# Causal linear attention with rotary embedding, then a routed expert layer

A Trainium2 kernel in raw Bass, and a series of changes to it. Each change is traced through the code, then its result is given.

The kernel walks 4096 tokens in eight blocks of 512 (`NB`, `B`), each block cut into four tiles of 128 (`NT`). Every operation is added to a part (`setup`, `att` or `moe`) with an engine, a slot, an event name or `None`, and a list of waits. `close` sorts each engine's operations by slot and numbers the events, and an `att` or `moe` operation whose slot is at least `SLOTS` runs `late` stages after its block's first stage, so neighbouring blocks overlap. Eight PSUM tensors (`G`, `U`, `Y`, `FR`, `BK`) serve attention, norm, router and experts, and SBUF buffers carry results between engines. Order between engines comes from the listed waits, turned into semaphore counts per part, `late` value and engine, and from the DMA semaphores.

## The inputs

The reference program's inputs, by name, type and shape:

~~~text
L0_attn_x: float32 [1, 4096, 256]
L0_attn_w_qkv: float32 [256, 768]
L0_attn_w_out: float32 [256, 256]
L0_ffn_Wg: float32 [8, 256, 256]
L0_ffn_Wu: float32 [8, 256, 256]
L0_ffn_Wd: float32 [8, 256, 256]
L0_ffn_Wr: float32 [256, 8]
L0_ffn_temperature: float32 [1]
~~~

## The kernel

This version passes the check below. Parts that the changes do not touch are left out, as marked.

~~~python
from contextlib import ExitStack
import numpy as np
import concourse.bass as bass
from concourse import mybir
F32 = mybir.dt.float32
F32R = mybir.dt.float32r
F16 = mybir.dt.float16
BF16 = mybir.dt.bfloat16
ALU = mybir.AluOpType
ACT = mybir.ActivationFunctionType
AX = mybir.AxisListType
P = 128
N, D = 4096, 256
B = 512
NB = N // B
NT = B // P
KD = D // P
H, HD = 16, 16
HALF = HD // 2
NP = H // 2
E, I = 8, 256
KI = I // P
UNITS = E * KI
W1 = HD + 1
WV = 3 * W1
SCALE = float(HD ** -0.25)
EPS = 1e-5
ASCALE = 1.0 / 16.0
G_CENTER = 1.0 / float(np.e)
G_LOWER = 0.5 - float(np.log(4.0 / 3.0))
G_UPPER = 0.5
SLOTS = 3 * UNITS
F0, TSTEP = 4, 9
Z0 = 49
M0 = 66
LATE = (M0 + SLOTS + 4) // SLOTS
DMA = "dma"
NWB = 3
class Part:
    def __init__(self, name):
        self.name = name
        self.ops = {e: [] for e in ENGINES}
        self.number = {}
        self.count = {}
    def add(self, engine, slot, event, fn, *waits):
        if engine == "scalar_dma":
            engine, event = "scalar", DMA
        late = int(slot // SLOTS) if self.name != "setup" else 0
        self.ops[engine].append((slot, late, event, fn, waits))
    def close(self):
        for engine, ops in self.ops.items():
            ops.sort(key=lambda op: op[0])
            for _, late, event, _, _ in ops:
                if event not in (None, DMA):
                    n = self.count.get((late, engine), 0) + 1
                    self.count[late, engine] = n
                    self.number[engine, event] = late, n
ENGINES = ("tensor", "scalar", "vector", "gpsimd", "sync")
def bcast(ap, axis, n):
    ap = ap.unsqueeze(axis)
    shape = list(ap.shape)
    shape[axis] = n
    return ap.broadcast_to(shape)
def build(nc, x, xT, w_qkv, w_out, Wg, Wu, Wd, Wr, temperature, tab, outT, w_scr, x1_scr):
    ctx = ExitStack()
    def sb(name, shape, dt=F32):
        return ctx.enter_context(nc.sbuf_tensor(name, shape, dt))
    def sem(name):
        return ctx.enter_context(nc.semaphore(name))
    with ctx:
# ... lines 71 to 105 left out
        am = sb("am", [P, 2, 4 * P])
        a_p = [sb(f"a_{s}", [P, H, P], F16) for s in ("hi", "lo")]
        osb = sb("osb", [P, H, W1])
        den = sb("den", [P, H])
        rec = sb("rec", [P, H])
        onrm = sb("onrm", [P, D])
        st_d = sb("st_d", [P, NP, W1])
        st_s = sb("st_s", [P, NP, W1])
        st_r = sb("st_r", [P, NP, W1])
        st_x = sb("st_x", [P, NP, 3, W1], BF16)
        x1 = sb("x1", [P, KD, B])
        sq = sb("sq", [P, B])
        rt = sb("rt", [P, B])
        R = {n: sb(f"r_{n}", [P, NT, E]) for n in
             ("z", "th", "inh", "zone", "zone2", "dist", "e1", "fb", "w0", "eq", "c", "s1", "nd", "s2", "fw", "w", "wo")}
        R1 = {n: sb(f"q_{n}", [P, NT]) for n in ("ws", "no", "yes", "m", "ix", "m2", "ix2", "fs", "w2")}
        x2 = [sb(f"x2_{s}", [P, KD, B], F32R) for s in ("hi", "lo")]
        x1r = sb("x1r", [P, KD, B])
        wb = sb("wb", [P, NWB, B])
        hb = sb("hb", [P, 2, B])
        h_p = [sb(f"h_{s}", [P, 2, B], F32R) for s in ("hi", "lo")]
        G, U, Y0, Y1, R0, R1b, R2, R3 = (
            ctx.enter_context(nc.psum_tensor(n, [P, 512], F32))
            for n in ("gate", "up", "y0", "y1", "front0", "front1", "back0", "back1"))
        Y, FR, BK = [Y0, Y1], [R0, R1b], [R2, R3]
        dma_names = ("c_temp", "c_wr", "c_wqkv", "c_wout", "x_raw", "x_nat0", "x_nat1", "tab", "x1_out", "w_out",
                     "x1_in", "y_out") + tuple(f"wb{i}" for i in range(NWB)) + tuple(f"slab{i}" for i in range(NWB))
        carrier = sem("carrier")
        dsem = {n: sem(f"dma_{n}") for n in dma_names}
        setup, att, moe = (Part(n) for n in ("setup", "att", "moe"))
        parts = {"setup": setup, "att": att, "moe": moe}
        def at(part, engine, *event):
            return (part, engine, event, 0)
        def before(part, engine, *event):
            return (part, engine, event, 1)
        def dma(name, per_block, k, back=0):
            return ("dma", name, (per_block, k), back)
        def S(engine, *event):
            return at("setup", engine, *event)
# ... lines 145 to 147 left out
        add("sync", 0, None, lambda e, b: e.dma_start(wq_raw, w_qkv.rearrange("(k p) n -> p k n", p=P))
            .then_inc(dsem["c_wqkv"], 16))
        add("sync", 0, None, lambda e, b: e.dma_start(wo_raw, w_out.rearrange("(k p) n -> p k n", p=P))
            .then_inc(dsem["c_wout"], 16))
        add("sync", 0, None, lambda e, b: e.dma_start(wr_sb[:, :, :], Wr.rearrange("(k p) n -> p k n", p=P))
            .then_inc(dsem["c_wr"], 16))
        add("sync", 0, None, lambda e, b: e.dma_start(temp[:, :], temperature.rearrange("(a n) -> a n", a=1)
                                                      .broadcast_to([P, 1])).then_inc(dsem["c_temp"], 16))
        add("vector", 0, ("ones",), lambda e, b: e.memset(mean_w[:, :], 1.0 / D))
        add("vector", 0, ("mhalf",), lambda e, b: e.memset(mhalf[:, :], -0.5))
        add("vector", 0, ("rtemp",), lambda e, b: e.reciprocal(rtemp[:, :], temp[:, :]), ("once", "c_temp", 1, 0))
        add("vector", 0, ("rtemp2",), lambda e, b: e.tensor_scalar(rtemp[:, :], rtemp[:, :], 0.5, None, ALU.mult),
            S("vector", "rtemp"))
        add("gpsimd", 0, ("id0",), lambda e, b: e.memset(ident[:, :], 0.0))
        add("gpsimd", 0, ("mask0",), lambda e, b: e.memset(cmask[:, :], ASCALE))
        add("gpsimd", 0, ("id",), lambda e, b: e.affine_select(
            out=ident[:, :], in_=ident[:, :], compare_op=ALU.not_equal, fill=1.0, base=0,
            pattern=[[-1, P]], channel_multiplier=1), S("gpsimd", "id0"))
        add("gpsimd", 0, ("mask",), lambda e, b: e.affine_select(
            out=cmask[:, :], in_=cmask[:, :], compare_op=ALU.is_ge, fill=0.0, base=0,
            pattern=[[1, P]], channel_multiplier=-1), S("gpsimd", "mask0"))
        add("gpsimd", 0, ("iota_i",), lambda e, b: e.iota(iota_i[:, :], pattern=[[1, E]], base=0, channel_multiplier=0))
        add("vector", 0, ("iota",), lambda e, b: e.tensor_copy(iota[:, :], iota_i[:, :]), S("gpsimd", "iota_i"))
        add("vector", 0, ("id16",), lambda e, b: e.tensor_copy(ident16[:, :], ident[:, :]), S("gpsimd", "id"))
        add("vector", 0, ("z_qbd",), lambda e, b: e.memset(qbd[:, :, :, :].rearrange("p a b c -> p (a b c)"), 0.0))
        add("vector", 0, ("z_vx",), lambda e, b: e.memset(vx[:, :, :, :].rearrange("p a b c -> p (a b c)"), 0.0))
        add("vector", 0, ("one_vx",), lambda e, b: e.memset(vx[:, :, 0, HD], 1.0), S("vector", "z_vx"))
        add("vector", 0, ("z_sx",), lambda e, b: e.memset(st_x[:, :, :, :].rearrange("p a b c -> p (a b c)"), 0.0))
        add("vector", 0, ("z_rt",), lambda e, b: e.memset(rt[:, :], 0.0))
        add("vector", 0, ("z_ss",), lambda e, b: e.memset(st_s[:, :, :].rearrange("p a b -> p (a b)"), 0.0))
        def col_means(e, b):
            for k in range(KD):
                e.matmul(R0[:, :], mean_w[:, :], wq_raw[:, k, 0:2 * D], start=(k == 0), stop=(k == KD - 1))
            for k in range(KD):
                m = e.matmul(R1b[:, 0:D], mean_w[:, :], wq_raw[:, k, 2 * D:], start=(k == 0), stop=(k == KD - 1))
            return m
        add("tensor", 0, ("colmean",), col_means, S("vector", "ones"), ("once", "c_wqkv", 1, 0))
        for k in range(KD):
            add("vector", 1, ("wc", k, 0), lambda e, b, k=k: e.tensor_tensor(
                wq_raw[:, k, 0:2 * D], wq_raw[:, k, 0:2 * D], R0[:, :], ALU.subtract), S("tensor", "colmean"))
            add("vector", 1, ("wc", k, 1), lambda e, b, k=k: e.tensor_tensor(
                wq_raw[:, k, 2 * D:], wq_raw[:, k, 2 * D:], R1b[:, 0:D], ALU.subtract), S("tensor", "colmean"))
            add("scalar", 1, ("wqkv_hi", k), lambda e, b, k=k: e.activation(
                wqkv_p[0][:, k, :], wq_raw[:, k, :], ACT.Copy), S("vector", "wc", k, 0), S("vector", "wc", k, 1))
            add("vector", 2, ("wqkv_lo", k), lambda e, b, k=k: e.tensor_tensor(
                wqkv_p[1][:, k, :], wq_raw[:, k, :], wqkv_p[0][:, k, :].bitcast(F32), ALU.subtract),
                S("scalar", "wqkv_hi", k))
# ... lines 195 to 199 left out
        for n, (src, dst, ex_) in enumerate(slabs):
# ... lines 201 to 205 left out
            add("sync", slot, None, lambda e, b, raw=raw, src=src, ex_=ex_, s=s: e.dma_start(
                raw, src[ex_].rearrange("(k p) n -> p k n", p=P)).then_inc(dsem[f"slab{s}"], 16), *free)
            add("scalar", slot, ("slab_hi", n), lambda e, b, raw=raw, dst=dst, ex_=ex_: e.activation(
                dst[0][:, ex_, :, :], raw, ACT.Copy), ("once", f"slab{s}", n // NWB + 1, 0))
# ... lines 210 to 213 left out
        def A(engine, *event):
            return at("att", engine, *event)
        def Ab(engine, *event):
            return before("att", engine, *event)
        def An(engine, *event):
            return ("att", engine, event, -1)
        def M(engine, *event):
            return at("moe", engine, *event)
        def Mb(engine, *event):
            return before("moe", engine, *event)
        add = att.add
        add("sync", 0, None, lambda e, b: e.dma_start(
            xraw[:, :, :], xT[:, bass.ds(b, B)].rearrange("(k p) n -> p k n", p=P)).then_inc(dsem["x_raw"], 16),
            Ab("vector", "x1", KD - 1))
        add("sync", 0, None, lambda e, b: e.dma_start(
            tabs[:, :, :], tab[bass.ds(b, B), :].rearrange("(t p) n -> p t n", p=P)).then_inc(dsem["tab"], 16),
            Ab("vector", "cos", NT - 1), Ab("gpsimd", "sin2", NT - 1))
        for k in range(KD):
# ... lines 232 to 235 left out
        for t in range(NT):
# ... lines 237 to 239 left out
            add("sync", max(0, f - 6), None, lambda e, b, t=t, s=s: e.dma_start(
                xnat[:, s, :], x[bass.ds(b + t * P, P), :]).then_inc(dsem[f"x_nat{s}"], 16),
                (A if t >= 2 else Ab)("vector", "bn", t - 2 if t >= 2 else t + 2))
            add("vector", max(0, f - 2), ("bn", t), lambda e, b, s=s: e.bn_stats(bst[:, :], xnat[:, s, :]),
# ... lines 244 to 248 left out
            add("gpsimd", max(0, f - 2), ("rstd1", t), lambda e, b, t=t: e.tensor_tensor(
                rstd1[:, t:t + 1], ve[:, t:t + 1], mhalf[:, 0:1], ALU.pow),
                A("vector", "ve", t), Ab("scalar", "v", t), S("vector", "mhalf"))
            def qkv(e, b, tok=tok):
                n = 0
                for k in range(KD):
                    for xi, wis in ((0, (0, 1)), (1, (0,))):
                        for wi in wis:
                            lhs = xo[xi][:, k, tok]
                            first, last = n == 0, n == 3 * KD - 1
                            e.matmul(R0[:, :], lhs, wqkv_p[wi][:, k, 0:2 * D], start=first, stop=last)
                            m = e.matmul(R1b[:, 0:D], lhs, wqkv_p[wi][:, k, 2 * D:], start=first, stop=last)
                            n += 1
                return m
            prev_t = (lambda eng, *ev: A(eng, *ev, t - 1)) if t else (lambda eng, *ev: Ab(eng, *ev, NT - 1))
            add("tensor", f, ("qkv", t), qkv, A("scalar", "x_hi", KD - 1), A("vector", "x_lo", KD - 1),
                prev_t("vector", "kT"), prev_t("vector", "qT1"), prev_t("scalar", "qT0"),
                S("vector", "wqkv_lo", KD - 1), *((Ab("scalar", "th"),) if t == 1 else ()))
            add("scalar", f, ("qk", t), lambda e, b, t=t: e.activation(
                qk[:, :], R0[:, :], ACT.Copy, scale=rstd1[:, t:t + 1]),
                A("tensor", "qkv", t), A("gpsimd", "rstd1", t), prev_t("vector", "q_lo"), prev_t("gpsimd", "k_lo"))
            add("scalar", f, ("v", t), lambda e, b, t=t: e.activation(
                vs[:, :], R1b[:, 0:D], ACT.Copy, scale=rstd1[:, t:t + 1]), prev_t("gpsimd", "v3"))
            qk_h = qk[:, :].rearrange("p (h s d) -> p h s d", s=2, d=HALF)
            r2_h = rop2[:, :].rearrange("p (h s d) -> p h s d", s=2, d=HALF)
            add("vector", f + 1, ("cos", t), lambda e, b, t=t: e.tensor_tensor(
                rop[:, :].rearrange("p (h d) -> p h d", d=HALF), qk[:, :].rearrange("p (h d) -> p h d", d=HALF),
                bcast(tabs[:, t, 0:HALF], 1, 4 * H), ALU.mult),
                A("scalar", "qk", t), dma("tab", 1, 1), prev_t("scalar", "relu"), prev_t("scalar", "exp"))
            for s2, at_ in ((0, HALF), (1, 2 * HALF)):
                add("gpsimd", f + 1, ("sin" + str(s2 + 1), t), lambda e, b, t=t, s2=s2, at_=at_: e.tensor_tensor(
                    r2_h[:, :, s2, :], qk_h[:, :, 1 - s2, :], bcast(tabs[:, t, at_:at_ + HALF], 1, 2 * H), ALU.mult),
                    A("scalar", "qk", t), dma("tab", 1, 1), prev_t("vector", "phi"))
            add("vector", f + 2, ("rope", t), lambda e, b: e.tensor_tensor(rop[:, :], rop[:, :], rop2[:, :], ALU.add),
                A("vector", "cos", t), A("gpsimd", "sin1", t), A("gpsimd", "sin2", t))
# ... lines 284 to 309 left out
            def turn(e, b, dst, first):
                for p in range(NP):
                    m = e.transpose(dst[:, p, :], stack[:, first + 2 * p:first + 2 * p + 2, :, :]
                                    .rearrange("p h c d -> p (h c d)"), ident16[:, :])
                return m
            add("tensor", f + 6, ("k_T", t), lambda e, b, d=kTp: turn(e, b, d, H),
                A("scalar", "k_hi", t), A("gpsimd", "k_lo", t), A("scalar", "qk", t), S("vector", "id16"),
                *((Ab("scalar", "wt"),) if t == 1 else ()))
            add("tensor", f + 6, ("q_T", t), lambda e, b, d=qTp: turn(e, b, d, 0),
                A("scalar", "q_hi", t), A("vector", "q_lo", t), A("scalar", "v", t))
            add("vector", f + 6, ("kT", t), lambda e, b, s_=kTp: e.tensor_copy(kT[:, :, :], s_),
                A("tensor", "k_T", t), prev_t("tensor", "qk3"))
            add("scalar", f + 6, ("qT0", t), lambda e, b, s_=qTp: e.activation(qbd[0:64, :, 0, :], s_[0:64], ACT.Copy),
                A("tensor", "q_T", t), prev_t("tensor", "av1"), S("vector", "z_qbd"))
            add("vector", f + 6, ("qT1", t), lambda e, b, s_=qTp: e.tensor_copy(qbd[64:P, :, 1, :], s_[64:P]),
                A("tensor", "q_T", t), prev_t("tensor", "av1"))
            for r in range(4):
                bank, g = BK[r % 2], f + 8 + r // 2
                if r >= 2:
                    free = (A("vector", f"mask{r - 2}", t),)
                elif t:
                    free = (A("vector", "st1", t - 1), A("vector", "o_lo", t - 1))
                else:
                    free = (Ab("scalar", "lgT"), Ab("vector", "ln2", KD - 1))
                add("tensor", g, (f"qk{r}", t), lambda e, b, r=r, bank=bank: [e.matmul(
                    bank[:, 2 * P * j:2 * P * (j + 1)], kT[:, 2 * r + j, :],
                    qbd[:, 2 * r + j, :, :].rearrange("p a b -> p (a b)"), start=True, stop=True)
                    for j in range(2)][-1],
                    A("vector", "kT", t), A("vector", "qT1", t), A("scalar", "qT0", t), *free)
                add("vector", g, (f"mask{r}", t), lambda e, b, r=r, bank=bank: e.tensor_tensor(
                    am[:, r % 2, :].rearrange("p (h n) -> p h n", h=4), bank[:, :].rearrange("p (h n) -> p h n", h=4),
                    bcast(cmask[:, :], 1, 4), ALU.mult),
                    A("tensor", f"qk{r}", t), S("gpsimd", "mask"),
                    A("gpsimd", f"a_lo{r - 2}", t) if r >= 2 else prev_t("gpsimd", f"a_lo{r + 2}"))
                a4 = am[:, r % 2, :].rearrange("p (h n) -> p h n", h=4)
                add("scalar", g, (f"a_hi{r}", t), lambda e, b, r=r, a4=a4: e.activation(
                    a_p[0][:, 4 * r:4 * r + 4, :], a4, ACT.Copy),
                    A("vector", f"mask{r}", t), prev_t("tensor", "av1"))
                add("gpsimd", g, (f"a_lo{r}", t), lambda e, b, r=r, a4=a4: e.tensor_tensor(
                    a_p[1][:, 4 * r:4 * r + 4, :], a4, a_p[0][:, 4 * r:4 * r + 4, :], ALU.subtract),
                    A("scalar", f"a_hi{r}", t))
            def attend(e, b, g):
                for h in range(8 * g, 8 * g + 8):
                    o = BK[g][:, (h % 8) * WV:(h % 8 + 1) * WV]
                    e.matmul(o, qbd[:, h // 2, h % 2, :], st_x[:, h // 2, :, :].rearrange("p a b -> p (a b)"),
                             start=(h % 8 == 0), stop=False, skip_group_check=True)
                for h in range(8 * g, 8 * g + 8):
                    o = BK[g][:, (h % 8) * WV:(h % 8 + 1) * WV]
                    for a in a_p:
                        m = e.matmul(o, a[:, h, :], vx[:, h, :, :].rearrange("p a b -> p (a b)"),
                                     start=False, stop=(h % 8 == 7), skip_group_check=True)
                return m
# ... lines 362 to 370 left out
            def state(e, b):
                for p in range(NP):
                    m = e.matmul(BK[p // 4][:, (p % 4) * 2 * WV:(p % 4 + 1) * 2 * WV],
                                 stack[:, H + 2 * p:H + 2 * p + 2, :, :].rearrange("p h c d -> p (h c d)"),
                                 vx[:, 2 * p:2 * p + 2, :, :].rearrange("p h a b -> p (h a b)"),
                                 start=(p % 4 == 0), stop=(p % 4 == 3), skip_group_check=True)
                return m
# ... lines 378 to 416 left out
        def proj(e, b):
            for m_ in range(KD):
                n = 0
                for k in range(KD):
                    for wi, xi in ((0, 0), (1, 0), (0, 1)):
                        mm = e.matmul(BK[m_][:, :], wout_p[wi][:, k, m_ * P:(m_ + 1) * P], xo[xi][:, k, :],
                                      start=(n == 0), stop=(n == 3 * KD - 1))
                        n += 1
            return mm
        add("tensor", z, ("proj",), proj, A("scalar", "o_hi", NT - 1), A("vector", "o_lo", NT - 1),
            S("vector", "wout_lo"))
        for k in range(KD):
            add("vector", z, ("x1", k), lambda e, b, k=k: e.tensor_tensor(x1[:, k, :], BK[k][:, :], xraw[:, k, :], ALU.add),
                A("tensor", "proj"), Ab("scalar", "x2_hi", k), Ab("vector", "x2_lo", k))
        add("sync", z, None, lambda e, b: e.dma_start(x1_scr.rearrange("(k p) n -> p k n", p=P), x1[:, :, :])
            .then_inc(dsem["x1_out"], 16), A("vector", "x1", KD - 1), dma("x1_in", 1, 1, 1))
        add("tensor", z + 2, ("mean2",), lambda e, b: [e.matmul(
            R2[:, :], mean_w[:, :], x1[:, k, :], start=(k == 0), stop=(k == KD - 1)) for k in range(KD)][-1],
            A("vector", "x1", 0), A("vector", "x1", 1))
        for k in range(KD):
            add("vector", z + 2.5, ("xc", k), lambda e, b, k=k: e.tensor_tensor(
                x1[:, k, :], x1[:, k, :], R2[:, :], ALU.subtract), A("tensor", "mean2"), dma("x1_out", 1, 1))
            add("scalar", z + 2.5, ("sq", k), lambda e, b, k=k: e.activation(sq[:, :], x1[:, k, :], ACT.Square),
                A("vector", "xc", k), A("tensor", "var2", k - 1) if k else Ab("tensor", "v2T"))
            add("tensor", z + 4 + k, ("var2", k), lambda e, b, k=k: e.matmul(
                R3[:, :], mean_w[:, :], sq[:, :], start=(k == 0), stop=(k == KD - 1)),
                A("scalar", "sq", k), A("vector", "x1", 1))
        add("scalar", z + 5.5, ("v2r",), lambda e, b: e.activation(sq[:, :], R3[:, :], ACT.Copy),
            A("tensor", "var2", 1))
        add("tensor", z + 6.5, ("v2T",), lambda e, b: [e.transpose(
            R2[:, t * P:(t + 1) * P], sq[:, t * P:(t + 1) * P], ident[:, :]) for t in range(NT)][-1],
            A("scalar", "v2r"), A("vector", "xc", KD - 1))
        add("vector", z + 6.5, ("v2n",), lambda e, b: e.tensor_scalar(v2n[:, :], R2[:, 0::P], EPS, None, ALU.add),
            A("tensor", "v2T"))
        add("gpsimd", z + 6.5, ("r2n",), lambda e, b: e.tensor_tensor(r2n[:, :], v2n[:, :], mhalf[:, :], ALU.pow),
            A("vector", "v2n"))
        add("tensor", z + 8.5, ("rstd2",), lambda e, b: [e.transpose(
            R3[:, t * P:(t + 1) * P], r2n[:, t:t + 1].broadcast_to([P, P]), ident[:, :]) for t in range(NT)][-1],
            A("gpsimd", "r2n"))
        for k in range(KD):
            add("vector", z + 8.5, ("ln2", k), lambda e, b, k=k: e.tensor_tensor(
                x1[:, k, :], x1[:, k, :], R3[:, :], ALU.mult), A("tensor", "rstd2"))
        add("tensor", z + 10, ("logit",), lambda e, b: [e.matmul(
            R2[0:E, :], wr_sb[:, k, :], x1[:, k, :], start=(k == 0), stop=(k == KD - 1)) for k in range(KD)][-1],
            A("vector", "ln2", 0), A("vector", "ln2", 1), ("once", "c_wr", 1, 0))
        add("scalar", z + 10, ("lgT",), lambda e, b: e.activation(rt[0:E, :], R2[0:E, :], ACT.Copy),
            A("tensor", "logit"), dma("w_out", 1, 1, 1), S("vector", "z_rt"))
        add("tensor", z + 11.2, ("lg",), lambda e, b: [e.transpose(
            R1b[:, t * P:(t + 1) * P], rt[:, t * P:(t + 1) * P], ident[:, :]) for t in range(NT)][-1],
            A("scalar", "lgT"), An("vector", "qT1", 0), An("scalar", "qT0", 0))
        r_ = {n: v[:, :, :] for n, v in R.items()}
        q_ = {n: v[:, :] for n, v in R1.items()}
        lg = R1b[:, :].rearrange("p (t n) -> p t n", n=P)[:, :, 0:E]
        io = bcast(iota[:, :], 1, NT)
        V = "vector"
        steps = [
            ("scalar", "th", lambda e: e.activation(r_["th"], lg, ACT.Tanh, scale=rtemp[:, 0:1]), ()),
            (V, "inh", lambda e: e.tensor_scalar(r_["inh"], r_["th"], 0.5, 0.5, ALU.mult, ALU.add), ("th",)),
            (V, "off", lambda e: e.tensor_scalar(r_["nd"], r_["inh"], G_CENTER, None, ALU.subtract), ("inh",)),
            (V, "zone", lambda e: e.tensor_scalar(r_["zone"], r_["inh"], G_LOWER, None, ALU.is_ge), ("inh",)),
            (V, "dist", lambda e: e.scalar_tensor_tensor(
                out=r_["dist"], in0=r_["nd"], scalar=-1.0, in1=r_["nd"], op0=ALU.mult, op1=ALU.max), ("off",)),
            ("scalar", "e1", lambda e: e.activation(r_["e1"], r_["dist"], ACT.Exp, scale=-1.0 / 0.1), ("dist",)),
            ("scalar", "fb", lambda e: e.activation(r_["fb"], r_["dist"], ACT.Exp, scale=-1.0 / 0.3), ("dist",)),
            (V, "zone2", lambda e: e.scalar_tensor_tensor(
                out=r_["zone2"], in0=r_["inh"], scalar=G_UPPER, in1=r_["zone"], op0=ALU.is_le, op1=ALU.mult), ("zone",)),
            (V, "m", lambda e: e.tensor_reduce(q_["m"], r_["dist"], AX.X, ALU.min), ("dist",)),
            (V, "eq", lambda e: e.tensor_tensor(r_["eq"], r_["dist"], bcast(q_["m"], 2, E), ALU.not_equal), ("m",)),
            (V, "w0", lambda e: e.tensor_tensor(r_["w0"], r_["e1"], r_["zone2"], ALU.mult), ("e1", "zone2")),
            (V, "c", lambda e: e.scalar_tensor_tensor(
                out=r_["c"], in0=r_["eq"], scalar=99.0, in1=io, op0=ALU.mult, op1=ALU.add), ("eq",)),
            (V, "ws", lambda e: e.tensor_reduce(q_["ws"], r_["w0"], AX.X, ALU.add), ("w0",)),
            (V, "ix", lambda e: e.tensor_reduce(q_["ix"], r_["c"], AX.X, ALU.min), ("c",)),
            (V, "no", lambda e: e.tensor_scalar(q_["no"], q_["ws"], 1e-8, None, ALU.is_lt), ("ws",)),
            (V, "s1", lambda e: e.tensor_tensor(r_["s1"], io, bcast(q_["ix"], 2, E), ALU.is_equal), ("ix",)),
            (V, "yes", lambda e: e.tensor_scalar(q_["yes"], q_["ws"], 1e-8, None, ALU.is_ge), ("ws",)),
# ... lines 493 to 495 left out
            (V, "m2", lambda e: e.tensor_reduce(q_["m2"], r_["nd"], AX.X, ALU.min), ("nd",)),
            (V, "fbn", lambda e: e.tensor_tensor(r_["fw"], r_["fb"], bcast(q_["no"], 2, E), ALU.mult), ("fb", "no")),
            (V, "eq2", lambda e: e.tensor_tensor(r_["eq"], r_["nd"], bcast(q_["m2"], 2, E), ALU.not_equal), ("m2", "c")),
            (V, "c2", lambda e: e.scalar_tensor_tensor(
                out=r_["c"], in0=r_["eq"], scalar=99.0, in1=io, op0=ALU.mult, op1=ALU.add), ("eq2",)),
            (V, "ix2", lambda e: e.tensor_reduce(q_["ix2"], r_["c"], AX.X, ALU.min), ("c2",)),
            (V, "s2", lambda e: e.tensor_tensor(r_["s2"], io, bcast(q_["ix2"], 2, E), ALU.is_equal), ("ix2",)),
            (V, "s12", lambda e: e.tensor_tensor(r_["s1"], r_["s1"], r_["s2"], ALU.add), ("s2",)),
            (V, "fw", lambda e: e.tensor_tensor(r_["fw"], r_["fw"], r_["s1"], ALU.mult), ("s12", "fbn")),
            (V, "w", lambda e: e.tensor_tensor(r_["w"], r_["w0"], r_["fw"], ALU.add), ("fw", "w1")),
            (V, "w2", lambda e: e.tensor_reduce(q_["w2"], r_["w"], AX.X, ALU.add), ("w",)),
            (V, "w3", lambda e: e.tensor_scalar(q_["w2"], q_["w2"], 1e-8, 2.0, ALU.max, ALU.mult), ("w2",)),
            (V, "w4", lambda e: e.reciprocal(q_["w2"], q_["w2"]), ("w3",)),
            (V, "wo", lambda e: e.tensor_tensor(r_["wo"], r_["w"], bcast(q_["w2"], 2, E), ALU.mult), ("w4",)),
        ]
        made_by = {name: eng for eng, name, _, _ in steps}
        for n, (eng, name, fn, needs) in enumerate(steps):
            waits = [A(made_by[need], need) for need in needs]
            if name == "th":
                waits += [A("tensor", "lg"), S("vector", "rtemp2")]
            if name == "inh":
                waits += [Ab("tensor", "w_T"), S("vector", "iota")]
            add(eng, z + 11.3 + n * 0.13, (name,), lambda e, b, fn=fn: fn(e), *waits)
        add("tensor", z + 16, ("w_T",), lambda e, b: [e.transpose(
            R0[0:E, t * P:(t + 1) * P], R["wo"][:, t, :], ident[:, :]) for t in range(NT)][-1],
            A("vector", "wo"), An("scalar", "qk", 1))
        add("scalar", z + 16, ("wt",), lambda e, b: e.activation(rt[0:E, :], R0[0:E, :], ACT.Copy), A("tensor", "w_T"),
            A("tensor", "lg"))
        add("scalar_dma", z + 16, None, lambda e, b: e.dma_start(w_scr, rt[0:E, :]).then_inc(dsem["w_out"], 16),
            A("scalar", "wt"), *[dma(f"wb{i}", len(range(i, E, NWB)), len(range(i, E, NWB)), 1) for i in range(NWB)])
        for k in range(KD):
            att.add("scalar", M0 - 1.1, ("x2_hi", k), lambda e, b, k=k: e.activation(x2[0][:, k, :], x1[:, k, :], ACT.Copy),
                A("vector", "ln2", k), Mb("tensor", "up", UNITS - 1))
            att.add("vector", M0 - 1.1, ("x2_lo", k), lambda e, b, k=k: e.tensor_tensor(
                x2[1][:, k, :], x1[:, k, :], x2[0][:, k, :].bitcast(F32), ALU.subtract), A("scalar", "x2_hi", k))
        add = moe.add
        add("sync", M0 + 6, None, lambda e, b: e.dma_start(x1r[:, :, :], x1_scr.rearrange("(k p) n -> p k n", p=P))
            .then_inc(dsem["x1_in"], 16), dma("x1_out", 1, 1), dma("y_out", 1, 1, 1), S("vector", "wout_lo"))
        for e_ in range(E):
            s, n = e_ % NWB, e_ // NWB + 1
            cnt = len(range(s, E, NWB))
            if e_ < NWB:
                last_use = max(x_ for x_ in range(E) if x_ % NWB == s)
                free = [Mb("vector", "gw", 2 * last_use + 1)] + last_slabs
            else:
                free = [M("vector", "gw", 2 * (e_ - NWB) + 1)]
            add("sync", M0 + (1 if e_ < NWB else 6 * (e_ - NWB) + 9), None, lambda e, b, e_=e_, s=s: e.dma_start(
                wb[:, s, :], w_scr[e_:e_ + 1, :].broadcast_to([P, B])).then_inc(dsem[f"wb{s}"], 16),
                dma("w_out", 1, 1), *free)
        def three(e, out, w, wsel, xs, xsel, start, stop):
            todo = [(wi, xi, k) for wi, xi in ((0, 0), (1, 0), (0, 1)) for k in range(len(wsel))]
            for n, (wi, xi, k) in enumerate(todo):
                m = e.matmul(out, wsel[k](w[wi]), xsel[k](xs[xi]), start=start and n == 0,
                             stop=stop and n == len(todo) - 1, skip_group_check=not (start and stop))
            return m
        for u in range(UNITS):
# ... lines 552 to 577 left out
            def down(e, b, u=u, e_=e_, m_=m_, hs=hs):
                for wi, hi in ((0, 0), (1, 0), (0, 1)):
                    for d in range(KD):
                        mm = e.matmul(Y[d][:, :], wd_p[wi][:, e_, m_, d * P:(d + 1) * P], h_p[hi][:, hs, :],
                                      start=(u == 0 and (wi, hi) == (0, 0)),
                                      stop=(u == UNITS - 1 and hi == 1), skip_group_check=True)
                return mm
            waits = [M("scalar", "h_hi", u), M("gpsimd", "h_lo", u)]
            if u == 0:
                waits += [Mb("vector", "y", k) for k in range(KD)]
            add("tensor", M0 + 3 * (u + 1) + 2, ("down", u), down, *waits)
        for k in range(KD):
            add("vector", M0 + SLOTS + 3, ("y", k), lambda e, b, k=k: e.tensor_tensor(
                x1r[:, k, :], Y[k][:, :], x1r[:, k, :], ALU.add), M("tensor", "down", UNITS - 1), dma("x1_in", 1, 1))
        add("scalar_dma", M0 + SLOTS + 4, None, lambda e, b: e.dma_start(
            outT[:, bass.ds(b, B)].rearrange("(k p) n -> p k n", p=P), x1r[:, :, :]).then_inc(dsem["y_out"], 16),
            M("vector", "y", KD - 1))
        for part in parts.values():
            part.close()
        sems = {(part.name, late, e): sem(f"{part.name}{late}_{e}")
                for part in parts.values() for late, e in part.count}
        def emit(engine, eng, stage, first, last):
            merged = []
            for n, (name, part) in enumerate(parts.items()):
                for slot, late, event, fn, waits in part.ops[engine]:
                    if (name == "setup" and first == 0) or (name != "setup" and 0 <= first - late and last - late < NB):
                        merged.append((slot - late * SLOTS, n, name, late, event, fn, waits))
            merged.sort(key=lambda x_: x_[:2])
            seen = {}
            rows = {late: (stage - late) * B if isinstance(stage, int) else eng.snap((stage - late) * B)
                    for late in range(LATE + 1)} if engine in ("sync", "scalar") else {}
            for _, _, name, late, event, fn, waits in merged:
                b = stage - late if name != "setup" else 0
                todo = []
                for kind, producer, w_event, back in waits:
                    if isinstance(b, int) and b - back >= NB:
                        continue
# ... lines 615 to 634 left out
                for n, (sm, value) in enumerate(todo):
                    eng.wait_ge(sm, value)
                    if engine == "sync" and not isinstance(b, int) and n + 1 < len(todo):
                        eng.sem_inc(carrier, 1)
# ... lines 639 to 641 left out
        def program(engine):
            def run(eng):
                for (name, late, owner), sm in sems.items():
                    if owner == engine and name != "setup":
# ... lines 646 to 654 left out
                if engine == "sync":
                    for n in ("x1_out", "w_out", "y_out"):
                        eng.wait_ge(dsem[n], 16 * (NB + (n == "y_out")))
            return run
        block = ctx.enter_context(nc.Block())
# ... lines 660 to 664 left out
def kernel(**inputs):
# ... lines 666 to 684 left out
    args = [nc.dram_tensor(n, list(a.shape), F32, kind="ExternalInput").ap() for n, a in arrays.items()]
    args.append(nc.dram_tensor("outT", [D, N], F32, kind="ExternalOutput").ap())
    args.append(nc.dram_tensor("w_scr", [E, B], F32, kind="Internal").ap())
    args.append(nc.dram_tensor("x1_scr", [D, B], F32, kind="Internal").ap())
# ... lines 689 to 692 left out
~~~

## The check

Each version is built for the chip and then run in the instruction-level simulator with its race detector on. The run must end, and the outputs must be finite and agree with the reference within bounds. A version can fail by a data race (a PSUM bank conflict among them), a semaphore race, a deadlock, NaN or inf, wrong values, a read of memory that it has not written, or a refusal by the build. The simulator fills memory that was never written with NaN and refuses most reads of bytes that still belong to an earlier tile.

## Change 1, to the kernel above

~~~diff
--- before.py
+++ after.py
@@ -437,17 +437,17 @@
             add("vector", z + 2.5, ("xc", k), lambda e, b, k=k: e.tensor_tensor(
                 x1[:, k, :], x1[:, k, :], R2[:, :], ALU.subtract), A("tensor", "mean2"), dma("x1_out", 1, 1))
             add("scalar", z + 2.5, ("sq", k), lambda e, b, k=k: e.activation(sq[:, :], x1[:, k, :], ACT.Square),
-                A("vector", "xc", k), A("tensor", "var2", k - 1) if k else Ab("tensor", "v2T"))
-            add("tensor", z + 4 + k, ("var2", k), lambda e, b, k=k: e.matmul(
-                R3[:, :], mean_w[:, :], sq[:, :], start=(k == 0), stop=(k == KD - 1)),
+                A("vector", "xc", k), A("tensor", "var2", k - 1) if k else Ab("tensor", "var2", KD - 1))
+            add("tensor", z + 4 + k, ("var2", k), lambda e, b, k=k: [e.matmul(
+                R3[:, t:t + 1], sq[:, t * P:(t + 1) * P], mean_w[:, 0:1], start=(k == 0 and t == 0),
+                stop=(k == KD - 1 and t == NT - 1), skip_group_check=True) for t in range(NT)][-1],
                 A("scalar", "sq", k), A("vector", "x1", 1))
-        add("scalar", z + 5.5, ("v2r",), lambda e, b: e.activation(sq[:, :], R3[:, :], ACT.Copy),
-            A("tensor", "var2", 1))
-        add("tensor", z + 6.5, ("v2T",), lambda e, b: [e.transpose(
-            R2[:, t * P:(t + 1) * P], sq[:, t * P:(t + 1) * P], ident[:, :]) for t in range(NT)][-1],
-            A("scalar", "v2r"), A("vector", "xc", KD - 1))
-        add("vector", z + 6.5, ("v2n",), lambda e, b: e.tensor_scalar(v2n[:, :], R2[:, 0::P], EPS, None, ALU.add),
-            A("tensor", "v2T"))
+        add("tensor", z + 4.5, ("logit",), lambda e, b: [e.matmul(
+            R2[:, t * E:(t + 1) * E], x1[:, k, t * P:(t + 1) * P], wr_sb[:, k, :], start=(k == 0 and t == 0),
+            stop=(k == KD - 1 and t == NT - 1), skip_group_check=True) for k in range(KD) for t in range(NT)][-1],
+            A("vector", "xc", 0), A("vector", "xc", 1), ("once", "c_wr", 1, 0))
+        add("vector", z + 6.5, ("v2n",), lambda e, b: e.tensor_scalar(v2n[:, :], R3[:, 0:NT], EPS, None, ALU.add),
+            A("tensor", "var2", KD - 1))
         add("gpsimd", z + 6.5, ("r2n",), lambda e, b: e.tensor_tensor(r2n[:, :], v2n[:, :], mhalf[:, :], ALU.pow),
             A("vector", "v2n"))
         add("tensor", z + 8.5, ("rstd2",), lambda e, b: [e.transpose(
~~~

The change takes the token variance straight into columns of `R3` by using `sq` as the stationary operand, drops `v2r` and `v2T`, and adds a token-major `logit` into `R2` while the later `logit` stays. Two things are to be checked: whether the four `var2` columns accumulate correctly in `R3` under one start flag, and whether `lgT`'s wait on the twice-registered `logit` resolves to the later one.

Each `var2` issues four matmuls of the form `R3[:, t:t + 1], sq[:, t * P:(t + 1) * P], mean_w[:, 0:1]`, so 128 tokens land in one column, summed with weight 1/256. Of the eight, only `k == 0 and t == 0` starts. The Trainium skill's page "PSUM — Partial Sum Buffer" says a start clears the written bits of the whole bank in the quadrants written; later matmuls overwrite clear bits and add on set ones. With 128 rows all quadrants clear, so columns 1 to 3 overwrite at `k == 0` and all four add at `k == 1`. `logit` between them writes `R2`, another bank. `v2n` waits on `var2`, and `rstd2` refills `R3` only after `r2n`.

The two `logit` entries have slots `z + 4.5` and `z + 10`. `close` sorts by slot and then assigns `self.number[engine, event] = late, n`, so the later entry's number stays, and `lgT` waits on that. The early one starts after both `xc` reads of `R2`. Its reads of `x1` precede `ln2`, which waits on `rstd2`, later on the in-order tensor engine.

Verdict: it passes the check.

Result: the version passed the check.

## Change 2, on top of change 1

~~~diff
--- before.py
+++ after.py
@@ -115,7 +115,7 @@
         st_x = sb("st_x", [P, NP, 3, W1], BF16)
         x1 = sb("x1", [P, KD, B])
         sq = sb("sq", [P, B])
-        rt = sb("rt", [P, B])
+        rt = sb("rt", [E, B])
         R = {n: sb(f"r_{n}", [P, NT, E]) for n in
              ("z", "th", "inh", "zone", "zone2", "dist", "e1", "fb", "w0", "eq", "c", "s1", "nd", "s2", "fw", "w", "wo")}
         R1 = {n: sb(f"q_{n}", [P, NT]) for n in ("ws", "no", "yes", "m", "ix", "m2", "ix2", "fs", "w2")}
@@ -173,7 +173,6 @@
         add("vector", 0, ("z_vx",), lambda e, b: e.memset(vx[:, :, :, :].rearrange("p a b c -> p (a b c)"), 0.0))
         add("vector", 0, ("one_vx",), lambda e, b: e.memset(vx[:, :, 0, HD], 1.0), S("vector", "z_vx"))
         add("vector", 0, ("z_sx",), lambda e, b: e.memset(st_x[:, :, :, :].rearrange("p a b c -> p (a b c)"), 0.0))
-        add("vector", 0, ("z_rt",), lambda e, b: e.memset(rt[:, :], 0.0))
         add("vector", 0, ("z_ss",), lambda e, b: e.memset(st_s[:, :, :].rearrange("p a b -> p (a b)"), 0.0))
         def col_means(e, b):
             for k in range(KD):
@@ -263,7 +262,7 @@
             prev_t = (lambda eng, *ev: A(eng, *ev, t - 1)) if t else (lambda eng, *ev: Ab(eng, *ev, NT - 1))
             add("tensor", f, ("qkv", t), qkv, A("scalar", "x_hi", KD - 1), A("vector", "x_lo", KD - 1),
                 prev_t("vector", "kT"), prev_t("vector", "qT1"), prev_t("scalar", "qT0"),
-                S("vector", "wqkv_lo", KD - 1), *((Ab("scalar", "th"),) if t == 1 else ()))
+                S("vector", "wqkv_lo", KD - 1))
             add("scalar", f, ("qk", t), lambda e, b, t=t: e.activation(
                 qk[:, :], R0[:, :], ACT.Copy, scale=rstd1[:, t:t + 1]),
                 A("tensor", "qkv", t), A("gpsimd", "rstd1", t), prev_t("vector", "q_lo"), prev_t("gpsimd", "k_lo"))
@@ -330,7 +329,7 @@
                 elif t:
                     free = (A("vector", "st1", t - 1), A("vector", "o_lo", t - 1))
                 else:
-                    free = (Ab("scalar", "lgT"), Ab("vector", "ln2", KD - 1))
+                    free = (Ab("vector", "z"), Ab("vector", "ln2", KD - 1))
                 add("tensor", g, (f"qk{r}", t), lambda e, b, r=r, bank=bank: [e.matmul(
                     bank[:, 2 * P * j:2 * P * (j + 1)], kT[:, 2 * r + j, :],
                     qbd[:, 2 * r + j, :, :].rearrange("p a b -> p (a b)"), start=True, stop=True)
@@ -455,22 +454,15 @@
             A("gpsimd", "r2n"))
         for k in range(KD):
             add("vector", z + 8.5, ("ln2", k), lambda e, b, k=k: e.tensor_tensor(
-                x1[:, k, :], x1[:, k, :], R3[:, :], ALU.mult), A("tensor", "rstd2"))
-        add("tensor", z + 10, ("logit",), lambda e, b: [e.matmul(
-            R2[0:E, :], wr_sb[:, k, :], x1[:, k, :], start=(k == 0), stop=(k == KD - 1)) for k in range(KD)][-1],
-            A("vector", "ln2", 0), A("vector", "ln2", 1), ("once", "c_wr", 1, 0))
-        add("scalar", z + 10, ("lgT",), lambda e, b: e.activation(rt[0:E, :], R2[0:E, :], ACT.Copy),
-            A("tensor", "logit"), dma("w_out", 1, 1, 1), S("vector", "z_rt"))
-        add("tensor", z + 11.2, ("lg",), lambda e, b: [e.transpose(
-            R1b[:, t * P:(t + 1) * P], rt[:, t * P:(t + 1) * P], ident[:, :]) for t in range(NT)][-1],
-            A("scalar", "lgT"), An("vector", "qT1", 0), An("scalar", "qT0", 0))
+                x1[:, k, :], x1[:, k, :], R3[:, :], ALU.mult), A("tensor", "rstd2"), A("tensor", "logit"))
         r_ = {n: v[:, :, :] for n, v in R.items()}
         q_ = {n: v[:, :] for n, v in R1.items()}
-        lg = R1b[:, :].rearrange("p (t n) -> p t n", n=P)[:, :, 0:E]
+        lg = R2[:, 0:NT * E].rearrange("p (t n) -> p t n", n=E)
         io = bcast(iota[:, :], 1, NT)
         V = "vector"
         steps = [
-            ("scalar", "th", lambda e: e.activation(r_["th"], lg, ACT.Tanh, scale=rtemp[:, 0:1]), ()),
+            (V, "z", lambda e: e.tensor_tensor(r_["z"], lg, bcast(r2n[:, :], 2, E), ALU.mult), ()),
+            ("scalar", "th", lambda e: e.activation(r_["th"], r_["z"], ACT.Tanh, scale=rtemp[:, 0:1]), ("z",)),
             (V, "inh", lambda e: e.tensor_scalar(r_["inh"], r_["th"], 0.5, 0.5, ALU.mult, ALU.add), ("th",)),
             (V, "off", lambda e: e.tensor_scalar(r_["nd"], r_["inh"], G_CENTER, None, ALU.subtract), ("inh",)),
             (V, "zone", lambda e: e.tensor_scalar(r_["zone"], r_["inh"], G_LOWER, None, ALU.is_ge), ("inh",)),
@@ -511,17 +503,19 @@
         made_by = {name: eng for eng, name, _, _ in steps}
         for n, (eng, name, fn, needs) in enumerate(steps):
             waits = [A(made_by[need], need) for need in needs]
+            if name == "z":
+                waits += [A("tensor", "logit"), A("gpsimd", "r2n")]
             if name == "th":
-                waits += [A("tensor", "lg"), S("vector", "rtemp2")]
+                waits += [S("vector", "rtemp2")]
             if name == "inh":
                 waits += [Ab("tensor", "w_T"), S("vector", "iota")]
-            add(eng, z + 11.3 + n * 0.13, (name,), lambda e, b, fn=fn: fn(e), *waits)
+            add(eng, z + 9 + n * 0.13, (name,), lambda e, b, fn=fn: fn(e), *waits)
         add("tensor", z + 16, ("w_T",), lambda e, b: [e.transpose(
             R0[0:E, t * P:(t + 1) * P], R["wo"][:, t, :], ident[:, :]) for t in range(NT)][-1],
             A("vector", "wo"), An("scalar", "qk", 1))
-        add("scalar", z + 16, ("wt",), lambda e, b: e.activation(rt[0:E, :], R0[0:E, :], ACT.Copy), A("tensor", "w_T"),
-            A("tensor", "lg"))
-        add("scalar_dma", z + 16, None, lambda e, b: e.dma_start(w_scr, rt[0:E, :]).then_inc(dsem["w_out"], 16),
+        add("scalar", z + 16, ("wt",), lambda e, b: e.activation(rt[:, :], R0[0:E, :], ACT.Copy), A("tensor", "w_T"),
+            dma("w_out", 1, 1, 1))
+        add("scalar_dma", z + 16, None, lambda e, b: e.dma_start(w_scr, rt[:, :]).then_inc(dsem["w_out"], 16),
             A("scalar", "wt"), *[dma(f"wb{i}", len(range(i, E, NWB)), len(range(i, E, NWB)), 1) for i in range(NWB)])
         for k in range(KD):
             att.add("scalar", M0 - 1.1, ("x2_hi", k), lambda e, b, k=k: e.activation(x2[0][:, k, :], x1[:, k, :], ACT.Copy),
~~~

The change drops the feature-major logit path, scales the token-major logits by `r2n` in a new step `z`, shrinks `rt` to `E` rows, and starts the router steps earlier. Two things are to be checked: whether every reader of `R2` finishes before `qk0` of the next block overwrites it, and whether `qkv` at `t == 1` is safe on `R0` and `R1b` without the `th` wait.

After `proj`, the readers of `R2` are `("x1", 0)` through `BK[0]`, both `xc`, and `z` through `lg = R2[:, 0:NT * E]`. All run on vector, at slots `z`, `z + 2.5` and `z + 9`, numbered in that order, so the count of `z` covers the rest. The next block's `qk0` waits on `Ab("vector", "z")`. `R3` is last read by `ln2`, which the same tuple names. `z` waits on `logit` and `r2n`, and `ln2` now waits on `logit` before it rescales `x1`, so the factor enters the logits once.

`lg` no longer lies in `R1b`, and the transposes that wrote it there are gone, so no router step touches that bank. `qkv` at `t == 1` keeps its waits on `kT`, `qT1` and `qT0` of tile 0, behind `k_T` and `q_T`, which wait on the `qk` and `v` reads. In `R0`, `w_T` waits on `An("scalar", "qk", 1)`, hence follows that `qkv`; `wt`'s read is fenced by `k_T`. `wt` writes all 8 rows of `rt` after the previous `w_out`.

Verdict: it passes the check.

Result: the version passed the check.

## Change 3, on top of change 2

~~~diff
--- before.py
+++ after.py
@@ -173,6 +173,7 @@
         add("vector", 0, ("z_vx",), lambda e, b: e.memset(vx[:, :, :, :].rearrange("p a b c -> p (a b c)"), 0.0))
         add("vector", 0, ("one_vx",), lambda e, b: e.memset(vx[:, :, 0, HD], 1.0), S("vector", "z_vx"))
         add("vector", 0, ("z_sx",), lambda e, b: e.memset(st_x[:, :, :, :].rearrange("p a b c -> p (a b c)"), 0.0))
+        add("vector", 0, ("z_rt",), lambda e, b: e.memset(rt[:, :], 0.0))
         add("vector", 0, ("z_ss",), lambda e, b: e.memset(st_s[:, :, :].rearrange("p a b -> p (a b)"), 0.0))
         def col_means(e, b):
             for k in range(KD):
@@ -262,7 +263,7 @@
             prev_t = (lambda eng, *ev: A(eng, *ev, t - 1)) if t else (lambda eng, *ev: Ab(eng, *ev, NT - 1))
             add("tensor", f, ("qkv", t), qkv, A("scalar", "x_hi", KD - 1), A("vector", "x_lo", KD - 1),
                 prev_t("vector", "kT"), prev_t("vector", "qT1"), prev_t("scalar", "qT0"),
-                S("vector", "wqkv_lo", KD - 1))
+                S("vector", "wqkv_lo", KD - 1), *((Ab("scalar", "th"),) if t == 1 else ()))
             add("scalar", f, ("qk", t), lambda e, b, t=t: e.activation(
                 qk[:, :], R0[:, :], ACT.Copy, scale=rstd1[:, t:t + 1]),
                 A("tensor", "qkv", t), A("gpsimd", "rstd1", t), prev_t("vector", "q_lo"), prev_t("gpsimd", "k_lo"))
~~~

The change puts back the setup memset `z_rt` on the smaller `rt` and the wait of `qkv` at `t == 1` on the previous block's `th`. Two things are to be checked: whether the `z_rt` memset is ordered before the first `wt` write to `rt`, and whether the `th` wait closes no cycle with `th` at its earlier slot.

`z_rt` is a slot 0 vector event in `setup`, and no wait names it. On scalar, `wqkv_hi` at slot 1 waits on `S("vector", "wc", k, 0)`. `setup` has one vector semaphore; among the printed events `z_rt` is number 11 and the first `wc` 13. The Trainium skill's page "PSUM — Partial Sum Buffer" calls VectorE's queue strict FIFO and says engine increments fire on completion, so reaching 13 means the memset has landed. `wt`, at `z + 16` with `Z0 = 49`, has `late` 1, and `0 <= first - late` keeps it out of the first stage, behind `wqkv_hi` on scalar. It then overwrites all 8 by 512 elements.

For the `th` wait, `emit` orders by `slot - late * SLOTS`. `th` is step 1, at 58.13, hence 10.13; `qkv` at `t == 1` stands at 4 + 9 = 13. `th` needs `z` at 10, which needs `logit` at 5.5 and `r2n` at 7.5, fed by `var2` at 6. Both tensor operations precede `qkv`, and on scalar `th` precedes `qk` of tile 1 at 13. Every link named points to an earlier place, so no circle forms.

Verdict: it passes the check.

Result: the version passed the check.

## Change 4, to the kernel above

~~~diff
--- before.py
+++ after.py
@@ -263,7 +263,7 @@
             prev_t = (lambda eng, *ev: A(eng, *ev, t - 1)) if t else (lambda eng, *ev: Ab(eng, *ev, NT - 1))
             add("tensor", f, ("qkv", t), qkv, A("scalar", "x_hi", KD - 1), A("vector", "x_lo", KD - 1),
                 prev_t("vector", "kT"), prev_t("vector", "qT1"), prev_t("scalar", "qT0"),
-                S("vector", "wqkv_lo", KD - 1), *((Ab("scalar", "th"),) if t == 1 else ()))
+                S("vector", "wqkv_lo", KD - 1))
             add("scalar", f, ("qk", t), lambda e, b, t=t: e.activation(
                 qk[:, :], R0[:, :], ACT.Copy, scale=rstd1[:, t:t + 1]),
                 A("tensor", "qkv", t), A("gpsimd", "rstd1", t), prev_t("vector", "q_lo"), prev_t("gpsimd", "k_lo"))
~~~

The change removes the wait of `qkv` at `t == 1` on the previous block's `th`. Two things are to be checked: whether the remaining waits keep `qkv` from writing `R1b` until `th` has read `lg` there, and whether the tensor queue still places the `lg` transposes before that `qkv` and after the `qT0` and `qT1` reads they wait for.

`lg` is a view of `R1b`, written by four tensor transposes and read by `th` on scalar. `qkv` writes `R1b[:, 0:D]`. At `t == 1` its remaining waits are `x_hi`, `x_lo`, `kT`, `qT1` and `qT0` of tile 0, and the setup `wqkv_lo`. The previous block's `lg` itself waits on `An("vector", "qT1", 0)` and `An("scalar", "qT0", 0)`, the same tile 0 events of this block. Those events therefore finish before the transposes begin, and so before `th` reads. None of the waits lies behind `th`.

On the tensor queue `lg` stands at 60.2 - 48 = 12.2, after `q_T` of tile 0 at 10 and before `qkv` at 13, so the transposes do land in their place. Their completion releases `th` on scalar and also leaves the tensor engine free to go on to `qkv`, which overwrites columns 0 to 255 of the 512 while `th` reads 8 columns out of every 128. The Trainium skill's page "PSUM — Partial Sum Buffer" says such a pair in one bank and quadrant is not arbitrated: the write races the read.

Verdict: it fails with a data race.

Result: the version failed with a data race.

~~~text
PsumBankConflict: PSUM bank conflict (core 0): PE WRITE(front1) and the earlier Activation READ(front1) both use PSUM bank 5, partitions 0-31, and nothing orders them: the earlier instruction is Activation instruction #111 and engine PE is only synchronized with Activation instructions through #108. Two engines may not access one 2048-byte PSUM bank within the same 32-partition quadrant at the same time, reads included and whether or not their bytes overlap (here partitions 0-127 on Activation and 0-127 on PE): the bank is one single-ported RAM per partition and the hardware does not arbitrate. On trn2 the NEFF runs to completion and NRT reports TRAINIUM_NC_ERROR_TYPE_PSUM_COLLISION (NRT_EXEC_COMPLETED_WITH_ERR, code 1004), a colliding read can return corrupted data and a colliding Activation or DVE write is mostly dropped; measured for every pairing of a PE write, an Activation read or write and a DVE read or write in one block, clean across quadrants and across banks. Order the two with a semaphore wait, or put them on different banks. (neuron-cc's scheduler fences such pairs, in a pass concourse does not run; Tile serializes the accesses to each PSUM bank.)
[cut]
~~~

## Change 5, to the kernel above

~~~diff
--- before.py
+++ after.py
@@ -470,7 +470,8 @@
         io = bcast(iota[:, :], 1, NT)
         V = "vector"
         steps = [
-            ("scalar", "th", lambda e: e.activation(r_["th"], lg, ACT.Tanh, scale=rtemp[:, 0:1]), ()),
+            (V, "z", lambda e: e.tensor_tensor(r_["z"], lg, bcast(r2n[:, :], 2, E), ALU.mult), ()),
+            ("scalar", "th", lambda e: e.activation(r_["th"], r_["z"], ACT.Tanh, scale=rtemp[:, 0:1]), ("z",)),
             (V, "inh", lambda e: e.tensor_scalar(r_["inh"], r_["th"], 0.5, 0.5, ALU.mult, ALU.add), ("th",)),
             (V, "off", lambda e: e.tensor_scalar(r_["nd"], r_["inh"], G_CENTER, None, ALU.subtract), ("inh",)),
             (V, "zone", lambda e: e.tensor_scalar(r_["zone"], r_["inh"], G_LOWER, None, ALU.is_ge), ("inh",)),
~~~

The change inserts a vector step `z` that multiplies `lg` by `r2n`, and makes `th` read `r_["z"]` in place of `lg`. Two things are to be checked: whether `z` is ordered after the `lg` transposes that fill `R1b`, and whether the logits reaching `th` carry the `r2n` factor exactly once, given the `ln2` scaling of `x1`.

`z` stands in `steps` with `()` as its needs, and the loop adds extra waits only under `if name == "th":` and `if name == "inh":`. `z` therefore has no wait at all. Its input `lg` is `R1b`, filled by the tensor transposes at `z + 11.2`; `z` runs on vector at `z + 11.3`, another queue. The newest `att` tensor events that vector has waited for by then are `qk0` and `qk1` of the next block's tile 0, through their masks at slot 12; `rstd2`, through `ln2`, is older. All of these stand ahead of the transposes, at 12.2. So vector may read `R1b` while the tensor engine still writes the same bank. `th` still waits on `lg`, but that does not hold back `z`: a data race.

The factor is a second fault. `rstd2` spreads `r2n` over `R3`, `ln2` multiplies `x1` by it, and `logit` uses that `x1`, so `lg` already carries `r2n`; `z` applies it again. Values are compared only when a run ends, while the unordered read occurs as `z` executes, so the race is met first.

Verdict: it fails with a data race.

Result: the version failed with a data race.

~~~text
PsumBankConflict: PSUM bank conflict (core 0): DVE READ(front1) and the earlier PE WRITE(front1) both use PSUM bank 5, partitions 0-31, and nothing orders them: the earlier instruction is PE instruction #442 and engine DVE is only synchronized with PE instructions through #438. Two engines may not access one 2048-byte PSUM bank within the same 32-partition quadrant at the same time, reads included and whether or not their bytes overlap (here partitions 0-127 on PE and 0-127 on DVE): the bank is one single-ported RAM per partition and the hardware does not arbitrate. On trn2 the NEFF runs to completion and NRT reports TRAINIUM_NC_ERROR_TYPE_PSUM_COLLISION (NRT_EXEC_COMPLETED_WITH_ERR, code 1004), a colliding read can return corrupted data and a colliding Activation or DVE write is mostly dropped; measured for every pairing of a PE write, an Activation read or write and a DVE read or write in one block, clean across quadrants and across banks. Order the two with a semaphore wait, or put them on different banks. (neuron-cc's scheduler fences such pairs, in a pass concourse does not run; Tile serializes the accesses to each PSUM bank.)
[cut]
~~~
